# A change to a kernel

A Trainium2 kernel in raw Bass. Each change is traced through the code before it is run; then its result is given, and at the end why.

## The inputs

From the reference program:

~~~python
kernel_name = 'mk_seq_postln_d2_jaxref_r8_9c2f17'
~~~

The reference program's inputs, by name, type and shape:

~~~text
L0_attn_hidden_states: float32 [4, 512, 256]
L0_attn_Wq: float32 [2048, 256]
L0_attn_bq: float32 [2048]
L0_attn_Wk: float32 [512, 256]
L0_attn_bk: float32 [512]
L0_attn_Wv: float32 [512, 256]
L0_attn_bv: float32 [512]
L0_attn_Wo: float32 [256, 2048]
L0_ffn_select_weight: float32 [8, 256, 8]
L0_ffn_select_mean_diff: float32 [8, 256]
L0_ffn_imp_center: float32 [8]
L0_ffn_imp_slope: float32 [8]
L0_ffn_lora_update: float32 [8, 256, 8]
L0_ffn_lora_degen: float32 [8, 256, 8]
L0_ffn_bias_w: float32 [8, 256]
L0_ffn_debias_w: float32 [8, 256]
L1_attn_Wq: float32 [256, 256]
L1_attn_Wk: float32 [256, 256]
L1_attn_Wv: float32 [256, 256]
L1_attn_Wo: float32 [256, 256]
L1_attn_bo: float32 [256]
L1_ffn_G: float32 [256, 8]
L1_ffn_gate_w: float32 [8, 32, 256]
L1_ffn_up_w: float32 [8, 32, 256]
L1_ffn_down_w: float32 [8, 256, 32]
L1_ffn_lora_A: float32 [8, 16, 256]
L1_ffn_lora_B: float32 [8, 256, 16]
~~~

## The kernel

This version passes the check below. Parts that the changes do not touch are left out, as marked.

~~~python
from contextlib import ExitStack
import concourse.bass as bass
from concourse import mybir
F32 = mybir.dt.float32
F32R = mybir.dt.float32r
ALU = mybir.AluOpType
ACT = mybir.ActivationFunctionType
AX = mybir.AxisListType
P = 128
B, T, D = 4, 512, 256
KD = D // P
NT = T // P
# ... lines 13 to 19 left out
U0 = E0 * R0 + E0
Z_MIN = -85.0
H1, DH1 = 16, 16
SCALE1 = DH1 ** -0.5
ROWS_S = 3 * DH1
ROWS_ST = ROWS_S + 2
# ... lines 26 to 31 stand in the diff
WB = E1 * F1
W1 = WA + WB + E1
def tile(x, b, t):
    return x[:, NT * b + t, :] if isinstance(b, int) else x[:, bass.ds(NT * b + t, 1), :].rearrange("p o n -> p (o n)")
# ... lines 36 to 43 left out
def at_least(eng, sem, value):
    if not isinstance(value, int) or value > 0:
        eng.wait_ge(sem, value)
# ... lines 47 to 50 left out
        self.eng, self.sem, self.base, self.n = eng, sem, each * b, 0
# ... lines 52 to 66 left out
def layer0_attention(nc, a, kept):
    with ExitStack() as ctx:
        def sb(name, shape, dt=F32):
            return ctx.enter_context(nc.sbuf_tensor(name, [P] + shape, dt))
        def ps(name):
            return ctx.enter_context(nc.psum_tensor(name, [P, 512], F32))
        def sem(name):
            return ctx.enter_context(nc.semaphore(name))
        xs, stats = kept.xs, kept.stats
        wkv_hi, wkv_lo = kept.wkv[:, 0], kept.wkv[:, 1]
        wq_hi, wq_lo = sb("wq_hi", [KD, H0 * DH0], F32R), sb("wq_lo", [KD, H0 * DH0], F32R)
        wo = sb("wo0", [H0, D])
# ... lines 79 to 189 left out
        def _(pe):
            def key_value(b, t):
                tok = slice(t * P, (t + 1) * P)
# ... lines 193 to 264 left out
            def project(b, n):
# ... lines 266 to 273 left out
                for t in range(NT):
                    tok = slice(t * P, (t + 1) * P)
# ... lines 276 to 385 left out
        def _(dve):
# ... lines 387 to 431 left out
            def invert_tokens(b, half_, i):
                dve.wait_ge(den_ready, 2 * b + half_ + 1)
                tok = slice(i * T // 2, (i + 1) * T // 2)
# ... lines 435 to 512 left out
def update_attention_experts(nc, a, kept, out):
    with ExitStack() as ctx:
        def sb(name, shape, dt=F32, parts=P):
            return ctx.enter_context(nc.sbuf_tensor(name, [parts] + shape, dt))
        def sem(name):
            return ctx.enter_context(nc.semaphore(name))
        xs, stats = kept.xs, kept.stats
        ident, ones, fw, md, slope, center, rank = kept.consts.values()
# ... lines 521 to 523 left out
        wo, bo = sb("wo1", [2, D]), sb("bo", [D])
        win_hi, win_lo = sb("win_hi", [KD, W1], F32R), sb("win_lo", [KD, W1], F32R)
        down1 = sb("down1", [3, D])
# ... lines 527 to 535 left out
        hm = sb("hm", [NT, U0])
        hmT = sb("hmT", [T], parts=U0)
# ... lines 538 to 546 left out
        ctT, rsum, cx = sb("ctT", [T]), sb("rsum", [NT, 4]), sb("cx", [NT, D])
        xk = sb("xk", [2, NT, D])
        x3T_hi, x3T_lo = sb("x3T_hi", [KD, T], F32R), sb("x3T_lo", [KD, T], F32R)
        th, sg, uw = sb("th", [2, E1 * F1]), sb("sg", [E1 * F1]), sb("uw", [E1 * F1])
        hid = sb("hid", [NT, 3 * P])
        turned = sb("turned", [3, T])
        hidT = turned
# ... lines 554 to 560 left out
                  "rstd": sb(f"ln{i}_rstd", [NT])} for i in (2, 3, 4)}
        side = [ctx.enter_context(nc.psum_tensor(f"side{i}", [P, 512], F32)) for i in range(2)]
        side_k = [x[:, :].rearrange("p (k n) -> p k n", k=KD) for x in side]
        side_t = side_k
        bank_s = [ctx.enter_context(nc.psum_tensor(f"bank_s{i}", [P, 512], F32)) for i in range(2)]
        bank_st = [ctx.enter_context(nc.psum_tensor(f"bank_st{i}", [P, 512], F32)) for i in range(2)]
# ... lines 567 to 569 left out
        tile_banks = tuple(bank[:, 0:D] for bank in bank_s + bank_st)
# ... lines 571 to 576 left out
        half_ready, zeros_ready, v_ones_ready, k_ones_in = sem("half_ready"), sem("zeros_ready"), sem("v_ones_ready"), sem("k_ones_in")
        fprod_ready, fsum_done, fconst_ready = sem("fprod_ready"), sem("fsum_done"), sem("fconst_ready")
        rstd1_ready, x1_ready = sem("rstd1_ready"), sem("x1_ready")
# ... lines 580 to 582 left out
        hmT_done, hmT_ready, up_done, r2_ready = sem("hmT_done"), sem("hmT_ready"), sem("up_done"), sem("r2_ready")
        bn_ready, merge_step, var_ready, rstd_ready, shift_ready, x_ready = (
            {i: sem(f"ln{i}_{n}_ready") for i in (2, 3, 4)} for n in ("bn", "merge", "var", "rstd", "shift", "x"))
# ... lines 586 to 593 left out
        ct_ready, ctT_done, rsum_ready, cx_ready = sem("ct_ready"), sem("ctT_done"), sem("rsum_ready"), sem("cx_ready")
        wo_done, r3_ready = sem("wo_done"), sem("r3_ready")
        x3T_done, x3T_hi_ready, x3T_lo_ready = sem("x3T_done"), sem("x3T_hi_ready"), sem("x3T_lo_ready")
        up_in_done, gate_in_done = sem("up_in_done"), sem("gate_in_done")
# ... lines 598 to 606 stand in the diff
        def _(sp):
            def load_stack(b, i):
                half_, keys = divmod(i, 2)
                stack = ks if keys else qs
                base = ROW_TILE * half_
                hi_rows, lo_row = ((0, DH1), 2 * DH1) if keys else ((0, 2 * DH1), DH1)
                def rows_out(src, row):
                    sp.dma_start(stack[base + row:base + row + DH1, b % 2, :, :].bitcast(F32),
                                 src[:, i % 2, :].bitcast(F32)).then_inc(stack_in[half_], 16)
                at_least(sp, st_done, 64 * (b - 1))
                sp.wait_ge(qk_hi_ready, 4 * b + i + 1)
                for row in hi_rows:
                    rows_out(qk_hi, row)
                sp.wait_ge(qk_lo_ready, 4 * b + i + 1)
                rows_out(qk_lo, lo_row)
            def shift(b, g):
                sp.wait_ge(sh_ready, 4 * b + g + 1)
                heads = slice(4 * (g % 2), 4 * (g % 2) + 4)
                for i in range(2):
                    row = ROW_TILE * (g // 2) + ROWS_S + i
                    sp.dma_start(qs[row:row + 1, b % 2, heads, :].bitcast(F32), sh[4 * i:4 * i + 4, :].bitcast(F32)).then_inc(shift_in, 16)
# ... lines 628 to 634 stand in the diff
                    load_stack(b + 1, 0)
# ... lines 636 to 643 left out
                if b + 1 < B:
# ... lines 645 to 651 stand in the diff
                sp.dma_start(ks[row:row + 2, :, :, :].rearrange("p a h (c m) -> p (a h c) m", m=P).bitcast(F32),
                             ones_row[:, :].rearrange("p (o m) -> p o m", o=1).broadcast_to([2, H1 * NT, P]).bitcast(F32)).then_inc(k_ones_in, 16)
# ... lines 654 to 658 left out
            store(B - 2)
# ... lines 660 to 667 stand in the diff
                pool.wait_ge(var_ready[i], b + 1)
                pool.tensor_tensor(ln[i]["rstd"][:, :], ln[i]["var"][:, :], half[:, 0:NT], ALU.pow).then_inc(rstd_ready[i], 1)
                pool.wait_ge(rstd_ready[i], b + 1)
                pool.tensor_tensor(ln[i]["shift"][:, :], ln[i]["mean_neg"][:, :], ln[i]["rstd"][:, :], ALU.mult).then_inc(shift_ready[i], 1)
            def hidden_update(b):
                pool.wait_ge(gate_ready, b + 1)
                for t in range(NT):
                    pool.tensor_tensor(hm[:, t, 0:E0 * R0].rearrange("p (n r) -> p n r", r=R0),
                                       pr[:, t, E0 * S0:E0 * (S0 + R0)].rearrange("p (n r) -> p n r", r=R0),
                                       over_last(hm[:, t, E0 * R0:U0], R0), ALU.mult).then_inc(hm_ready, 1)
            def keep_x2(b):
                pool.wait_ge(x2T_done, 2 * (b + 1))
                pool.tensor_tensor(tiles(xs, b), xf[:, :, :], over_tiles(bo[:, :]), ALU.add).then_inc(x2_kept, 1)
            def body(b):
                if b + 1 < B:
                    rstd(2, b + 1)
                if b > 0:
                    rstd(3, b - 1)
                if b + 1 < B:
                    keep_x2(b + 1)
                if b > 1:
# ... lines 689 to 712 stand in the diff
        def _(pe):
            last_read = {}
            def take(bank):
                if bank in last_read:
                    pe.wait_ge(*last_read[bank])
            def turn(src, done, ready, b, i):
                pe.wait_ge(ready, NT * b + 2 * i + 2)
# ... lines 720 to 723 left out
                mm.then_inc(done, 1)
# ... lines 725 to 727 left out
            def select(b, i):
                pe.wait_ge(x1T_ready, 2 * b + i + 1)
                take(i)
                for t in range(2):
                    tok = (2 * i + t) * P
                    for k in range(KD):
                        mm = pe.matmul(side_t[i][:, t, 0:W0], x1T[:, k, tok:tok + P], fw[:, k, :], start=k == 0, stop=k == KD - 1)
                mm.then_inc(pr_done, 1)
# ... lines 736 to 746 stand in the diff
                for t in range(2):
                    tok = (2 * i + t) * P
                    mm = pe.matmul(side_t[i][:, t, :], hmT[:, tok:tok + P], down0[:, :], start=True, stop=True)
# ... lines 750 to 754 left out
            def query_key(b, i):
                pe.wait_ge(x2T_lo_ready, 2 * (b + 1))
                take(i % 2)
                first = (i % 2) * D + (i // 2) * P
# ... lines 759 to 766 left out
            def value(b, i):
                pe.wait_ge(x2T_lo_ready, 2 * (b + 1))
                take(i)
                for t in range(2):
                    tok = slice((2 * i + t) * P, (2 * i + t + 1) * P)
# ... lines 772 to 778 left out
            def heads_of(h, rows_):
                first = ROW_TILE * (h // (H1 // 2))
                return slice(first, first + rows_), h % (H1 // 2)
            def score(b, h, t):
                if h % 8 == 0 and t == 0:
                    pe.wait_ge(stack_in[h // 8], 16 * STACK_DMAS * (b + 1))
                u = 4 * h + t
                at_least(pe, max_ready, 64 * b + u - 1)
                part, slot = heads_of(h, ROWS_S)
                pe.matmul(bank_s[u % 2][:, :], qs[part, b % 2, slot, t * P:(t + 1) * P], ks[part, b % 2, slot, :],
                          start=True, stop=True).then_inc(s_done, 1)
            def turn_max(b, g):
                pe.wait_ge(nmax_lo_ready, 4 * b + g + 1)
                take("t")
                for t in range(NT):
                    mm = pe.transpose(bank_t[0:8, t * P:(t + 1) * P], nmax_parts[:, t, :].bitcast(F32), ident[:, :])
                mm.then_inc(maxT_done, 1)
                last_read["t"] = (sh_ready, 4 * b + g + 1)
            def turned_score(b, s, j):
# ... lines 798 to 802 left out
                part, slot = heads_of(h, ROWS_ST)
                pe.matmul(bank_st[u % 2][:, :], ks[part, b % 2, slot, kt * P:(kt + 1) * P], qs[part, b % 2, slot, :],
                          start=True, stop=True).then_inc(st_done, 1)
            def context(b, s):
                g, kt = divmod(s, 4)
                if s == 0:
                    pe.wait_ge(v_ready, 2 * (b + 1))
                    pe.wait_ge(v_ones_ready, 1)
# ... lines 811 to 817 left out
            def turn_context(b, g):
                pe.wait_ge(ct_ready, 4 * b + g + 1)
                take("t")
                for t in range(NT):
# ... lines 822 to 838 stand in the diff
            def route(b):
                pe.wait_ge(x3T_lo_ready, 2 * (b + 1))
                take("t")
# ... lines 842 to 853 left out
            def expert_part(b, t, cols, bank, done):
                tok = slice(t * P, (t + 1) * P)
# ... lines 856 to 860 left out
                mm.then_inc(done, 1)
            def expert_up(b, t):
                take(0)
                expert_part(b, t, slice(WA, WA + WB), side[0], up_in_done)
                last_read[0] = (uw_ready, NT * b + t + 1)
            def expert_gate(b, t):
                take(1)
                expert_part(b, t, slice(0, WA), side[1], gate_in_done)
# ... lines 869 to 904 stand in the diff
                        update(b + 1, n)
                    if n in (2, 3) and back2:
                        expert_out(b - 2, n - 2)
                    if n in (4, 5) and back:
                        out_project(b - 1, n - 4)
                    if n in (6, 7) and more:
                        turn_x2(b + 1, n - 6)
                    if n in (8, 9) and more:
                        query_key(b + 1, n - 8)
# ... lines 914 to 937 stand in the diff
                    if n in (11, 19):
# ... lines 939 to 945 stand in the diff
            pe.wait_ge(kept.consts_in, 16 * len(kept.consts))
# ... lines 947 to 956 left out
            turn_hm(0)
            for i in range(2):
                update(0, i)
            for i in range(2):
# ... lines 961 to 967 stand in the diff
            for i in range(2):
# ... lines 969 to 991 stand in the diff
            expert_gate(B - 1, 0)
            expert_up(B - 1, 0)
            turn_logits(B - 1)
            for t in range(1, NT):
                if t == NT - 1:
                    pe.wait_ge(rel_ready, B)
                expert_part(B - 1, t, slice(WA, WA + WB), last_banks[t][1], up_in_done)
# ... lines 999 to 1006 stand in the diff
                act.wait_ge(shift_ready[i], b + 1)
                for t in ts:
                    act.activation(x[:, t, :], x[:, t, :], ACT.Identity, bias=ln[i]["shift"][:, t:t + 1],
                                   scale=ln[i]["rstd"][:, t:t + 1]).then_inc(x_ready[i], 1)
            def x1T_out(b, i):
                act.wait_ge(x1T_done, 2 * b + i + 1)
                act.activation(x1T[:, :, half_tokens(i)], side_k[i], ACT.Copy).then_inc(x1T_ready, 1)
            def squares(b, ts):
                act.wait_ge(x1_ready, NT * (b + 1))
                at_least(act, hm_ready, NT * b)
                for t in ts:
                    act.activation(squared[:, t, :], xf[:, t, :], ACT.Square, accum_out=ssq[:, t:t + 1]).then_inc(ssq_ready, 1)
            def gate_exp(b):
                act.wait_ge(zc_ready, b + 1)
# ... lines 1021 to 1027 stand in the diff
            def qk_out(b, i):
                act.wait_ge(qk_done, 4 * b + i + 1)
                at_least(act, stack_in[1 - i // 2], 16 * STACK_DMAS * (b + i // 2))
                act.activation(qk_hi[:, i % 2, :], side[i % 2][:, :], ACT.Copy).then_inc(qk_hi_ready, 1)
            def value_out(b, i):
                act.wait_ge(v_ones_ready, 1)
                at_least(act, pv_done, SUBS * (b - 1))
                act.wait_ge(vp_done, 2 * b + i + 1)
                act.activation(v[:, b % 2, half_tiles(i), :, 0:DH1], side[i][:, :].rearrange("p (t h d) -> p t h d", t=2, d=DH1),
                               ACT.Copy).then_inc(v_ready, 1)
# ... lines 1038 to 1048 left out
            def context_out(b, g):
                act.wait_ge(pv_done, SUBS * b + 4 * g + 4)
                at_least(act, ctT_done, 4 * b + g)
                act.activation(ctT[:, :], bank_c[:, :], ACT.Copy).then_inc(ct_ready, 1)
            def x3T_out(b, i):
                act.wait_ge(x3T_done, 2 * b + i + 1)
                act.activation(x3T_hi[:, :, half_tokens(i)], side_k[i], ACT.Copy).then_inc(x3T_hi_ready, 1)
            def tanh(b, t, bank=side[1]):
                act.wait_ge(gate_in_done, NT * b + t + 1)
                at_least(act, sg_ready, NT * b + t - 1)
                act.activation(th[:, t % 2, :], bank[:, 0:E1 * F1], ACT.Tanh, scale=0.5).then_inc(th_ready, 1)
            def lgT_out(b):
                act.wait_ge(lgT_done, b + 1)
                act.activation(lgT, bank_t[0:E1, :], ACT.Copy).then_inc(lgT_ready, 1)
            def route_exp(b):
                act.wait_ge(rel_ready, b + 1)
# ... lines 1065 to 1078 stand in the diff
                    if n in (6, 7) and more:
                        x2T_out(b + 1, n - 6)
                    if n in (8, 9) and more:
                        qk_out(b + 1, n - 8)
                    if n in (8, 16, 24):
                        context_out(b, n // 8 - 1)
                    if n == 9 and back:
                        normalize(3, b - 1, xk[:, (b - 1) % 2])
                    if n in (10, 11) and back:
                        x3T_out(b - 1, n - 10)
# ... lines 1089 to 1117 stand in the diff
                x1T_out(0, i)
            squares(0, range(NT))
            for i, n0, n1, hi in ((0, 0, KD * 3 * D, wqkv_hi), (1, KD * 3 * D, KD * (3 * D + W1), win_hi)):
                act.wait_ge(raw_in[i], 16)
                act.activation(hi[:, :, :].rearrange("p k n -> p (k n)"), raw[:, n0:n1], ACT.Copy).then_inc(w_hi_ready, 1)
            gate_exp(0)
            hmT_out(0)
# ... lines 1125 to 1131 stand in the diff
            for i in range(2):
# ... lines 1133 to 1145 stand in the diff
            lgT_out(B - 1)
            route_exp(B - 1)
            for t in range(NT):
                tanh(B - 1, t, last_banks[t][0])
# ... lines 1150 to 1153 left out
        def _(dve):
            def normalize_x1(b, ts=range(NT)):
                at_least(dve, x2_kept, b)
                for t in ts:
                    dve.tensor_scalar(xf[:, t, :], tile(xs, b, t), tile(stats, b, t)[:, 0:1],
                                      rstd1[:, NT * b + t:NT * b + t + 1], ALU.add, ALU.mult).then_inc(x1_ready, 1)
# ... lines 1160 to 1166 left out
            def projections(b, i):
                dve.wait_ge(pr_done, 2 * b + i + 1)
                dve.tensor_tensor(pr[:, half_tiles(i), :], side_t[i][:, :, 0:W0],
                                  fconst[:, :].rearrange("p (o n) -> p o n", o=1).broadcast_to([P, 2, W0]), ALU.subtract).then_inc(pr_ready, 1)
# ... lines 1171 to 1174 left out
                dve.tensor_reduce(gt["score"][:, :, :], pr2[:, :, :].rearrange("p t (n s) -> p t n s", s=S0), AX.X, ALU.add)
# ... lines 1176 to 1183 left out
            def gate_pick(b):
# ... lines 1185 to 1192 left out
            def tile_stats(i, x, ts):
                for t in ts:
                    dve.bn_stats(ln[i]["bn"][:, t, :], x[:, t, :]).then_inc(bn_ready[i], 1)
            def merge(i, b):
                dve.wait_ge(bn_ready[i], NT * (b + 1))
                merge_stats(dve, Steps(dve, merge_step[i], MERGE_STEPS, b), ln[i]["bn"], ln[i]["tmp"],
                            by_tile(ln[i]["mean_neg"]), by_tile(ln[i]["var"])).then_inc(var_ready[i], 1)
# ... lines 1200 to 1206 left out
            def expert_stats(b, i):
                dve.wait_ge(r4_ready, 2 * b + i + 1)
                tile_stats(4, xk[:, b % 2], (2 * i, 2 * i + 1))
# ... lines 1210 to 1214 left out
            def x2T_rest(b, i):
                dve.wait_ge(x2T_hi_ready, 2 * b + i + 1)
                dve.tensor_tensor(x2T_lo[:, :, half_tokens(i)], side_k[i], x2T_hi[:, :, half_tokens(i)].bitcast(F32),
                                  ALU.subtract).then_inc(x2T_lo_ready, 1)
            def qk_rest(b, i):
                dve.wait_ge(qk_hi_ready, 4 * b + i + 1)
                dve.tensor_tensor(qk_lo[:, i % 2, :], side[i % 2][:, :], qk_hi[:, i % 2, :].bitcast(F32), ALU.subtract).then_inc(qk_lo_ready, 1)
            def maxima(b, h, ts):
                g, j = divmod(h, 4)
                for t in ts:
                    u = 4 * h + t
                    dve.wait_ge(s_done, 64 * b + u + 1)
                    dve.tensor_reduce(nmax[:, g, t, j:j + 1], bank_s[u % 2][:, :], AX.X, ALU.max, negate=True).then_inc(max_ready, 1)
            def split_maxima(b, g):
                dve.wait_ge(max_ready, 64 * b + 16 * (g + 1))
                at_least(dve, maxT_done, 4 * b + g)
                dve.tensor_copy(nmax_parts[:, :, 0:4], nmax[:, g, :, :]).then_inc(nmax_hi_ready, 1)
                dve.wait_ge(nmax_hi_ready, 4 * b + g + 1)
                dve.tensor_tensor(nmax_parts[:, :, 4:8], nmax[:, g, :, :], nmax_parts[:, :, 0:4].bitcast(F32), ALU.subtract).then_inc(nmax_lo_ready, 1)
            def context_out(b, g):
# ... lines 1235 to 1240 left out
                for t in range(NT):
                    cp = dve.tensor_tensor(cx[:, t, 4 * g * DH1:4 * (g + 1) * DH1].rearrange("p (j d) -> p j d", d=DH1),
                                           tj[:, t, :, 0:DH1], over_last(rsum[:, t, :], DH1), ALU.mult)
                cp.then_inc(cx_ready, 1)
# ... lines 1245 to 1251 stand in the diff
                dve.tensor_tensor(x3T_lo[:, :, half_tokens(i)], side_k[i], x3T_hi[:, :, half_tokens(i)].bitcast(F32),
                                  ALU.subtract).then_inc(x3T_lo_ready, 1)
            def by_expert(x):
                return x.rearrange("p (e f) -> p e f", e=E1)
            def weighted_up(b, t, bank=side[0]):
                if t == 0:
                    dve.wait_ge(w_ready, 2 * (b + 1))
                else:
                    dve.wait_ge(hid_ready, NT * b + t)
                dve.wait_ge(up_in_done, NT * b + t + 1)
                dve.tensor_tensor(by_expert(uw[:, :]), by_expert(bank[:, 0:WB]), over_last(rt["wh"][:, t, :], F1), ALU.mult).then_inc(uw_ready, 1)
            def hidden(b, t, bank=side[1]):
# ... lines 1264 to 1294 left out
                                         op0=ALU.mult, op1=ALU.mult).then_inc(w_ready, 1)
            def add_experts(b, i):
# ... lines 1297 to 1312 stand in the diff
                    if n in (1, 2) and more:
                        add_update(b + 1, n - 1)
                    if n in (3, 4) and back2:
                        add_experts(b - 2, n - 3)
                    if n in (3, 4) and more:
                        update_stats(b + 1, (0, 1) if n == 3 else (2, 3))
                    if n == 4 and more:
                        merge(2, b + 1)
                    if n in (5, 6) and back:
# ... lines 1322 to 1329 stand in the diff
                        qk_rest(b + 1, n - 9)
                    if n == 9:
                        split_maxima(b, 2)
                    if n in (10, 18, 26):
                        context_out(b, n // 8 - 1)
                    if n in (11, 12) and back:
# ... lines 1336 to 1367 stand in the diff
            for k in range(KD):
# ... lines 1369 to 1374 left out
                                     op0=ALU.mult, op1=ALU.mult).then_inc(fprod_ready, 1)
# ... lines 1376 to 1382 stand in the diff
            gate_pick(0)
# ... lines 1384 to 1389 left out
            update_stats(0, range(NT))
# ... lines 1391 to 1424 stand in the diff
            route_first(B - 1)
            route_second(B - 1)
            for t in range(NT):
# ... lines 1428 to 1438 stand in the diff
    def __init__(self, nc, ctx):
        def sb(name, shape):
            return ctx.enter_context(nc.sbuf_tensor(name, [P] + shape, F32))
        self.xs, self.stats = sb("xs", [B * NT, D]), sb("stats", [B * NT, 2])
# ... lines 1443 to 1509 left out
~~~

## The check

Each version is built for the chip and then run in the instruction-level simulator with its race detector on. The run must end, and the outputs must be finite and agree with the reference within bounds. A version can fail by a data race, a semaphore race, a deadlock, NaN or inf, wrong values, a read of memory that it has not written, or a refusal by the build. The simulator fills memory that was never written with NaN and refuses most reads of bytes that still belong to an earlier tile.

## Change 1, to the kernel above

~~~diff
--- before.py
+++ after.py
@@ -26,6 +26,8 @@
 ROW_TILE = 64
 SUBS = 16
 LEAD = 8
+FIRST_LEAD = 4
+FIRST_HALVES = 2 * (LEAD - FIRST_LEAD)
 SLOTS = 8
 E1, F1, R1 = 8, 32, 16
 WA = E1 * F1 + E1 * R1
@@ -598,9 +600,19 @@
         th_ready, uw_ready, sg_ready, hid_ready = sem("th_ready"), sem("uw_ready"), sem("sg_ready"), sem("hid_ready")
         lgT_done, lgT_ready, lg_done = sem("lgT_done"), sem("lgT_ready"), sem("lg_done")
         route_step, rel_ready, re_ready, w_ready = sem("route_step"), sem("rel_ready"), sem("re_ready"), sem("w_ready")
-        hidT_done, hidT_ready, down_done, r4_ready, stored = (
-            sem("hidT_done"), sem("hidT_ready"), sem("down_done"), sem("r4_ready"), sem("stored"))
+        hidT_done, hidT_ready, down_done, r4_ready = sem("hidT_done"), sem("hidT_ready"), sem("down_done"), sem("r4_ready")
+        down1_in, stored = sem("down1_in"), [sem("stored0"), sem("stored1")]
         STACK_DMAS = 6
+        def scores_beside(b, n, j):
+            if b == 0 and n < FIRST_HALVES:
+                first = 4 * FIRST_LEAD + 4 * n + 2 * (j % 2)
+                return [(0, first), (0, first + 1)]
+            u = 4 * (n // 2 + LEAD) + j
+            if u < 64:
+                return [(b, u)]
+            return [(b + 1, u - 64)] if b + 1 < B else []
+        def expert_half(b):
+            return 20 if b + 1 < B else 16
         CONSTS = [(down0, "down0"), (bo, "bo"), (wo, "wo1")]
         block = ctx.enter_context(nc.Block())
         @block.sync
@@ -628,7 +640,7 @@
             def store(b):
                 sp.wait_ge(x_ready[4], NT * (b + 1))
                 sp.dma_start(out.rearrange("b (c p h) d -> b p c (h d)", p=P, h=2)[b],
-                             xk[:, b % 2, :, :].rearrange("p (c h) d -> p c (h d)", h=2)).then_inc(stored, 16)
+                             xk[:, b % 2, :, :].rearrange("p (c h) d -> p c (h d)", h=2)).then_inc(stored[b % 2], 16)
             def body(b):
                 shift(b, 1)
                 if b + 1 < B:
@@ -645,7 +657,7 @@
                     shift(b + 1, 0)
             for dst, name in CONSTS:
                 sp.dma_start(whole(dst), a[name]).then_inc(consts_in, 16)
-            sp.dma_start(down1[:, :, :], a["down1"]).then_inc(stored, 16)
+            sp.dma_start(down1[:, :, :], a["down1"]).then_inc(down1_in, 16)
             sp.wait_ge(ones_row_ready, 1)
             for half_ in range(2):
                 row = ROW_TILE * half_ + ROWS_S
@@ -660,8 +672,9 @@
             for c in range(2):
                 sp.wait_ge(x_ready[4], NT * (B - 1) + 2 * (c + 1))
                 sp.dma_start(out[B - 1, c * 2 * P:(c + 1) * 2 * P].rearrange("(p h) d -> p (h d)", h=2),
-                             xk[:, (B - 1) % 2, 2 * c:2 * c + 2, :].rearrange("p h d -> p (h d)")).then_inc(stored, 16)
-            sp.wait_ge(stored, 16 * (B + 2))
+                             xk[:, (B - 1) % 2, 2 * c:2 * c + 2, :].rearrange("p h d -> p (h d)")).then_inc(stored[(B - 1) % 2], 16)
+            sp.wait_ge(stored[0], 16 * (B // 2))
+            sp.wait_ge(stored[1], 16 * (B // 2 + 1))
         @block.gpsimd
         def _(pool):
             def rstd(i, b):
@@ -689,24 +702,25 @@
                     rstd(4, b - 2)
                 if b + 2 < B:
                     hidden_update(b + 2)
+                if b + 1 == B:
+                    rstd(4, b - 1)
             pool.memset(half[:, :], -0.5).then_inc(half_ready, 1)
             pool.wait_ge(half_ready, 1)
-            for i, part in enumerate((slice(0, NT), slice(NT, B * NT))):
+            def rstd_x1(part):
                 pool.tensor_tensor(rstd1[:, part].rearrange("p (t o) -> p t o", o=1), stats[:, part, 1:2],
                                    half[:, part].rearrange("p (t o) -> p t o", o=1), ALU.pow).then_inc(rstd1_ready, 1)
-                pool.wait_ge(rstd1_ready, i + 1)
+            rstd_x1(slice(0, NT))
+            hidden_update(0)
             pool.memset(v[:, :, :, :, :], 0.0).then_inc(zeros_ready, 1)
             pool.wait_ge(zeros_ready, 1)
             pool.memset(v[:, :, :, :, DH1:DH1 + 1], 1.0).then_inc(v_ones_ready, 1)
-            pool.wait_ge(v_ones_ready, 1)
-            hidden_update(0)
+            rstd_x1(slice(NT, B * NT))
             pool.wait_ge(consts_in, 16 * len(CONSTS))
             rstd(2, 0)
             keep_x2(0)
             hidden_update(1)
             for b in range(B):
                 body(b)
-            rstd(4, B - 2)
             rstd(3, B - 1)
             rstd(4, B - 1)
         @block.tensor
@@ -736,11 +750,11 @@
                 last_read[i] = (pr_ready, 2 * b + i + 1)
             def turn_hm(b):
                 pe.wait_ge(hm_ready, NT * (b + 1))
-                take(1)
+                take(0)
                 for t in range(NT):
-                    mm = pe.transpose(side[1][0:U0, t * P:(t + 1) * P], hm[:, t, :], ident[:, :])
+                    mm = pe.transpose(side[0][0:U0, t * P:(t + 1) * P], hm[:, t, :], ident[:, :])
                 mm.then_inc(hmT_done, 1)
-                last_read[1] = (hmT_ready, b + 1)
+                last_read[0] = (hmT_ready, b + 1)
             def update(b, i):
                 pe.wait_ge(hmT_ready, b + 1)
                 take(i)
@@ -822,17 +836,21 @@
                     mm = pe.transpose(bank_t[:, t * P:(t + 1) * P], ctT[:, t * P:(t + 1) * P], ident[:, :])
                 mm.then_inc(ctT_done, 1)
                 last_read["t"] = (cx_ready, 4 * b + g + 1)
-            def out_project(b, c, to=None):
+            def out_project(b, c):
                 pe.wait_ge(cx_ready, 4 * (b + 1))
-                if to is None:
-                    take(c)
+                take(c)
                 for half_ in range(2):
                     for i in range(2):
-                        mm = pe.matmul(to[2 * c + half_] if to else side_t[c][:, half_, :], cx[:, 2 * half_ + i, c * P:(c + 1) * P], wo[:, i, :],
-                                       start=i == 0, stop=i == 1)
+                        mm = pe.matmul(side_t[c][:, half_, :], cx[:, 2 * half_ + i, c * P:(c + 1) * P], wo[:, i, :], start=i == 0, stop=i == 1)
                 mm.then_inc(wo_done, 1)
-                if to is None:
-                    last_read[c] = (r3_ready, 2 * b + c + 1)
+                last_read[c] = (r3_ready, 2 * b + c + 1)
+            def out_project_last(b):
+                pe.wait_ge(cx_ready, 4 * (b + 1))
+                for t in range(NT):
+                    c, half_ = divmod(t, 2)
+                    for i in range(2):
+                        mm = pe.matmul(tile_banks[t], cx[:, 2 * half_ + i, c * P:(c + 1) * P], wo[:, i, :], start=i == 0, stop=i == 1)
+                    mm.then_inc(wo_done, 1)
             def turn_x3(b, i):
                 turn(xk[:, b % 2], x3T_done, x_ready[3], b, i)
                 last_read[i] = (x3T_lo_ready, 2 * b + i + 1)
@@ -869,36 +887,39 @@
                 last_read[1] = (sg_ready, NT * b + t + 1)
             def turn_hidden(b, c):
                 pe.wait_ge(hid_ready, NT * (b + 1))
-                take(c % 2)
+                take((c + 1) % 2)
                 for t in range(NT):
-                    mm = pe.transpose(side[c % 2][:, t * P:(t + 1) * P], hid[:, t, c * P:(c + 1) * P], ident[:, :])
+                    mm = pe.transpose(side[(c + 1) % 2][:, t * P:(t + 1) * P], hid[:, t, c * P:(c + 1) * P], ident[:, :])
                 mm.then_inc(hidT_done, 1)
-                last_read[c % 2] = (hidT_ready, 3 * b + c + 1)
-            def expert_out(b, i, to=None):
+                last_read[(c + 1) % 2] = (hidT_ready, 3 * b + c + 1)
+            def expert_out(b, i):
+                pe.wait_ge(down1_in, 16)
                 pe.wait_ge(hidT_ready, 3 * (b + 1))
-                if to is None:
-                    take(i)
+                take(i)
                 for t in range(2):
                     tok = (2 * i + t) * P
                     for c in range(3):
-                        mm = pe.matmul(to[2 * i + t] if to else side_t[i][:, t, :], hidT[:, c, tok:tok + P], down1[:, c, :], start=c == 0, stop=c == 2)
+                        mm = pe.matmul(side_t[i][:, t, :], hidT[:, c, tok:tok + P], down1[:, c, :], start=c == 0, stop=c == 2)
                 mm.then_inc(down_done, 1)
-                if to is None:
-                    last_read[i] = (r4_ready, 2 * b + i + 1)
-            def pair(b, s, js):
-                for j in js:
-                    turned_score(b, s, j)
-                    if s + LEAD < H1:
-                        score(b, s + LEAD, j)
-                    elif b + 1 < B:
-                        score(b + 1, s + LEAD - H1, j)
+                last_read[i] = (r4_ready, 2 * b + i + 1)
+            def expert_out_last(b):
+                pe.wait_ge(hidT_ready, 3 * (b + 1))
+                for t in range(NT):
+                    for c in range(3):
+                        mm = pe.matmul(tile_banks[t], hidT[:, c, t * P:(t + 1) * P], down1[:, c, :], start=c == 0, stop=c == 2)
+                    mm.then_inc(down_done, 1)
+            def pair(b, n):
+                for j in ((2, 3) if n % 2 else (0, 1)):
+                    turned_score(b, n // 2, j)
+                    for batch, u in scores_beside(b, n, j):
+                        score(batch, u // 4, u % 4)
             def body(b):
                 more, most, back, back2 = b + 1 < B, b + 2 < B, b > 0, b > 1
+                e = expert_half(b)
                 for n in range(2 * SUBS):
-                    s = n // 2
-                    pair(b, s, (2, 3) if n % 2 else (0, 1))
-                    if n % 2 == 0 and s:
-                        context(b, s - 1)
+                    pair(b, n)
+                    if n % 2 == 0 and n:
+                        context(b, n // 2 - 1)
                     elif n == 0 and back:
                         context(b - 1, SUBS - 1)
                     if n < 2 and more:
@@ -914,24 +935,26 @@
                     if n in (10, 11) and back:
                         turn_x3(b - 1, n - 10)
                     if n in (12, 13) and more:
-                        query_key(b + 1, n - 10)
+                        value(b + 1, n - 12)
                     if n in (14, 15) and more:
-                        value(b + 1, n - 14)
+                        query_key(b + 1, n - 12)
                     if n in (16, 17) and most:
                         turn_x1(b + 2, n - 16)
-                    if n in (18, 22, 24, 26) and back:
-                        expert_up(b - 1, max(0, n // 2 - 10))
-                    if n in (19, 23, 25, 27) and back:
-                        expert_gate(b - 1, max(0, n // 2 - 10))
-                    if n in (20, 21) and most:
-                        select(b + 2, n - 20)
-                    if n in (28, 29, 30) and back:
-                        turn_hidden(b - 1, n - 28)
-                    if n == 31 and most:
+                    if n in (18, 19) and most:
+                        select(b + 2, n - 18)
+                    if n in (e, e + 2, e + 4, e + 6) and back:
+                        expert_up(b - 1, (n - e) // 2)
+                    if n in (e + 1, e + 3, e + 5, e + 7) and back:
+                        expert_gate(b - 1, (n - e) // 2)
+                    if n == 28 and most:
                         turn_hm(b + 2)
+                    if n in (e + 9, e + 10, e + 11) and back:
+                        turn_hidden(b - 1, n - e - 9)
+                    if n in (28, 29) and not more:
+                        expert_out(b - 1, n - 28)
                     if n == 1 and back:
                         turn_context(b - 1, 3)
-                    if n == 3:
+                    if n == 4:
                         turn_max(b, 1)
                     if n in (9, 17, 25):
                         turn_context(b, n // 8 - 1)
@@ -939,7 +962,7 @@
                         turn_max(b, n // 8 + 1)
                     if n == 13 and back:
                         route(b - 1)
-                    if n == 14 and back:
+                    if n == (15 if more else 14) and back:
                         turn_logits(b - 1)
                     if n == 27 and more:
                         turn_max(b + 1, 0)
@@ -961,7 +984,7 @@
                 turn_x2(0, i)
             pe.wait_ge(w_hi_ready, 2)
             pe.wait_ge(w_lo_ready, 2)
-            for i in range(4):
+            for i in range(2):
                 query_key(0, i)
             for i in range(2):
                 value(0, i)
@@ -969,23 +992,20 @@
                 turn_x1(1, i)
             for i in range(2):
                 select(1, i)
-            for h in range(LEAD):
+            for h in range(FIRST_LEAD):
                 for t in range(NT):
                     score(0, h, t)
-                if h == 3:
-                    turn_hm(1)
-                if h == 5:
-                    turn_max(0, 0)
+                if h < 2:
+                    query_key(0, 2 + h)
+            turn_hm(1)
+            turn_max(0, 0)
             pe.wait_ge(k_ones_in, 32)
             for b in range(B):
                 body(b)
             context(B - 1, SUBS - 1)
-            for i in range(2):
-                expert_out(B - 2, i)
             turn_context(B - 1, 3)
             pe.wait_ge(ct_ready, 4 * B)
-            for c in range(2):
-                out_project(B - 1, c, tile_banks)
+            out_project_last(B - 1)
             for i in range(2):
                 turn_x3(B - 1, i)
             route(B - 1)
@@ -999,8 +1019,7 @@
                 expert_part(B - 1, t, slice(0, WA), last_banks[t][0], gate_in_done)
             for c in range(3):
                 turn_hidden(B - 1, c)
-            for i in range(2):
-                expert_out(B - 1, i, tile_banks)
+            expert_out_last(B - 1)
         @block.scalar
         def _(act):
             def normalize(i, b, x, ts=range(NT)):
@@ -1021,7 +1040,7 @@
                 act.activation(gt["e"][:, :, :], gt["zc"][:, :, :], ACT.Exp, scale=-1.0).then_inc(ge_ready, 1)
             def hmT_out(b):
                 act.wait_ge(hmT_done, b + 1)
-                act.activation(hmT[:, :], side[1][0:U0, :], ACT.Copy).then_inc(hmT_ready, 1)
+                act.activation(hmT[:, :], side[0][0:U0, :], ACT.Copy).then_inc(hmT_ready, 1)
             def x2T_out(b, i):
                 act.wait_ge(x2T_done, 2 * b + i + 1)
                 act.activation(x2T_hi[:, :, half_tokens(i)], side_k[i], ACT.Copy).then_inc(x2T_hi_ready, 1)
@@ -1065,14 +1084,15 @@
                 act.activation(rt["e"][:, :, :], rt["rel"][:, :, :], ACT.Exp).then_inc(re_ready, 1)
             def hidden_out(b, c):
                 act.wait_ge(hidT_done, 3 * b + c + 1)
-                act.activation(hidT[:, c, :], side[c % 2][:, :], ACT.Copy).then_inc(hidT_ready, 1)
+                act.activation(hidT[:, c, :], side[(c + 1) % 2][:, :], ACT.Copy).then_inc(hidT_ready, 1)
             def body(b):
                 more, most, back, back2 = b + 1 < B, b + 2 < B, b > 0, b > 1
+                e = expert_half(b)
                 for n in range(2 * SUBS):
                     exponentials(b, n // 2, (2, 3) if n % 2 else (0, 1))
                     if n == 0 and back:
                         context_out(b - 1, 3)
-                    if n == 3:
+                    if n == 4:
                         shift_out(b, 1)
                     if n == 5 and more:
                         normalize(2, b + 1, xf)
@@ -1089,29 +1109,31 @@
                     if n in (11, 19):
                         shift_out(b, n // 8 + 1)
                     if n in (12, 13) and more:
-                        qk_out(b + 1, n - 10)
+                        value_out(b + 1, n - 12)
                     if n == 13 and back:
                         lgT_out(b - 1)
                     if n in (14, 15) and more:
-                        value_out(b + 1, n - 14)
+                        qk_out(b + 1, n - 12)
                     if n in (16, 17) and most:
                         x1T_out(b + 2, n - 16)
-                    if n == 16 and back:
+                    if n == (17 if more else 15) and back:
                         route_exp(b - 1)
                     if n in (17, 18) and most:
                         squares(b + 2, (0, 1) if n == 17 else (2, 3))
                     if n in (20, 21) and back2:
                         normalize(4, b - 2, xk[:, b % 2], (0, 1) if n == 20 else (2, 3))
-                    if n in (19, 23, 25, 27) and back:
-                        tanh(b - 1, max(0, n // 2 - 10))
-                    if n == 23 and most:
+                    if n in (e + 1, e + 3, e + 5, e + 7) and back:
+                        tanh(b - 1, (n - e) // 2)
+                    if n == 22 and most:
                         gate_exp(b + 2)
                     if n == 27 and more:
                         shift_out(b + 1, 0)
-                    if n in (28, 29, 30) and back:
-                        hidden_out(b - 1, n - 28)
-                    if n == 31 and most:
+                    if n == 28 and most:
                         hmT_out(b + 2)
+                    if n in (e + 9, e + 10, e + 11) and back:
+                        hidden_out(b - 1, n - e - 9)
+                    if n == 31 and not more:
+                        normalize(4, b - 1, xk[:, (b - 1) % 2])
             act.wait_ge(kept.consts_in, 16 * len(kept.consts))
             act.activation(ones_row[:, :], ones[0:2, :], ACT.Copy).then_inc(ones_row_ready, 1)
             for i in range(2):
@@ -1125,7 +1147,7 @@
             normalize(2, 0, xf)
             for i in range(2):
                 x2T_out(0, i)
-            for i in range(4):
+            for i in range(2):
                 qk_out(0, i)
             for i in range(2):
                 value_out(0, i)
@@ -1133,13 +1155,14 @@
                 x1T_out(1, i)
             squares(1, range(NT))
             gate_exp(1)
+            for i in (2, 3):
+                qk_out(0, i)
             hmT_out(1)
             shift_out(0, 0)
             act.wait_ge(w_lo_ready, 2)
             for b in range(B):
                 body(b)
             context_out(B - 1, 3)
-            normalize(4, B - 2, xk[:, B % 2])
             normalize(3, B - 1, xk[:, (B - 1) % 2])
             for i in range(2):
                 x3T_out(B - 1, i)
@@ -1245,7 +1268,7 @@
             def add_attention(b, i):
                 dve.wait_ge(wo_done, 2 * b + i + 1)
                 dve.wait_ge(x2_kept, b + 1)
-                dve.wait_ge(stored, 16 * max(b, 1))
+                at_least(dve, stored[b % 2], 16 * (b // 2))
                 dve.tensor_tensor(xk[:, b % 2, half_tiles(i), :], side_t[i], tiles(xs, b)[:, half_tiles(i), :], ALU.add).then_inc(r3_ready, 1)
             def x3T_rest(b, i):
                 dve.wait_ge(x3T_hi_ready, 2 * b + i + 1)
@@ -1297,16 +1320,16 @@
                 dve.wait_ge(down_done, 2 * b + i + 1)
                 ts = half_tiles(i)
                 dve.tensor_tensor(xk[:, b % 2, ts, :], side_t[i], xk[:, b % 2, ts, :], ALU.add).then_inc(r4_ready, 1)
-            def pair(b, s, ts):
-                if s + LEAD < H1:
-                    maxima(b, s + LEAD, ts)
-                elif b + 1 < B:
-                    maxima(b + 1, s + LEAD - H1, ts)
+            def pair(b, n):
+                for j in ((2, 3) if n % 2 else (0, 1)):
+                    for batch, u in scores_beside(b, n, j):
+                        maxima(batch, u // 4, (u % 4,))
             def body(b):
                 more, most, back, back2 = b + 1 < B, b + 2 < B, b > 0, b > 1
+                e = expert_half(b)
                 for n in range(2 * SUBS):
-                    pair(b, n // 2, (2, 3) if n % 2 else (0, 1))
-                    if n == 0:
+                    pair(b, n)
+                    if n == (0 if b else 3):
                         split_maxima(b, 1)
                     if n == 2 and back:
                         context_out(b - 1, 3)
@@ -1322,8 +1345,9 @@
                         add_attention(b - 1, n - 5)
                     if n in (6, 7) and back:
                         attention_stats(b - 1, n - 6)
-                    if n in (7, 8) and more:
-                        x2T_rest(b + 1, n - 7)
+                    if n == 7 and more:
+                        x2T_rest(b + 1, 0)
+                        x2T_rest(b + 1, 1)
                     if n == 8 and back:
                         merge(3, b - 1)
                     if n in (9, 10) and more:
@@ -1336,32 +1360,38 @@
                         x3T_rest(b - 1, n - 11)
                     if n in (11, 12) and back2:
                         expert_stats(b - 2, n - 11)
-                    if n in (13, 14) and more:
-                        qk_rest(b + 1, n - 11)
                     if n in (13, 14) and most:
                         normalize_x1(b + 2, (0, 1) if n == 13 else (2, 3))
-                    if n == 15 and back:
+                    if n == 14 and back2:
+                        merge(4, b - 2)
+                    if n in (15, 16) and more:
+                        qk_rest(b + 1, n - 13)
+                    if n == (16 if more else 15) and back:
                         route_rel(b - 1)
-                    if n == 15 and back2:
-                        merge(4, b - 2)
                     if n == 16:
                         split_maxima(b, 3)
-                    if n == 17 and back:
+                    if n == (18 if more else 16) and back:
                         route_first(b - 1)
-                    if n == 18 and back:
+                    if n == (19 if more else 17) and back:
                         route_second(b - 1)
-                    if n in (19, 23, 25, 27) and back:
-                        weighted_up(b - 1, max(0, n // 2 - 10))
-                    if n in (20, 24, 26, 28) and back:
-                        hidden(b - 1, max(0, n // 2 - 11))
-                    if n in (21, 22) and most:
-                        projections(b + 2, n - 21)
-                    if n == 22 and most:
+                    if n in (19, 20) and most:
+                        projections(b + 2, n - 19)
+                    if n == 20 and most:
                         gate_scores(b + 2)
+                    if n in (e + 1, e + 3, e + 5, e + 7) and back:
+                        weighted_up(b - 1, (n - e) // 2)
+                    if n in (e + 2, e + 4, e + 6, e + 8) and back:
+                        hidden(b - 1, (n - e) // 2 - 1)
+                    if n == 23 and most:
+                        gate_pick(b + 2)
                     if n == 25 and more:
                         split_maxima(b + 1, 0)
-                    if n == 27 and most:
-                        gate_pick(b + 2)
+                    if n in (29, 30) and not more:
+                        add_experts(b - 1, n - 29)
+                    if n == 31 and not more:
+                        expert_stats(b - 1, 0)
+                        expert_stats(b - 1, 1)
+                        merge(4, b - 1)
             dve.wait_ge(kept.consts_in, 16 * len(kept.consts))
             dve.wait_ge(rstd1_ready, 1)
             normalize_x1(0)
@@ -1376,7 +1406,6 @@
             dve.wait_ge(fsum_done, 1)
             dve.tensor_copy(fconst[:, :], bank_t[:, 0:W0]).then_inc(fconst_ready, 1)
             dve.wait_ge(fconst_ready, 1)
-            dve.wait_ge(rstd1_ready, 2)
             for i in range(2):
                 projections(0, i)
             gate_scores(0)
@@ -1391,34 +1420,38 @@
             merge(2, 0)
             for i in range(2):
                 x2T_rest(0, i)
-            for i in range(4):
+            for i in range(2):
                 qk_rest(0, i)
+            dve.wait_ge(rstd1_ready, 2)
             normalize_x1(1)
             for i in range(2):
                 projections(1, i)
             gate_scores(1)
+            maxima(0, 0, range(NT))
+            qk_rest(0, 2)
             gate_pick(1)
-            for h in range(LEAD):
+            maxima(0, 1, range(NT))
+            qk_rest(0, 3)
+            for h in range(2, FIRST_LEAD):
                 maxima(0, h, range(NT))
-                if h == 3:
-                    split_maxima(0, 0)
+            split_maxima(0, 0)
             for b in range(B):
                 body(b)
-            for i in range(2):
-                add_experts(B - 2, i)
             context_out(B - 1, 3)
             last = xk[:, (B - 1) % 2]
-            dve.wait_ge(stored, 16 * (B - 1))
+            def add_tile(t, done, base, other, ready):
+                dve.wait_ge(done, base + t + 1)
+                dve.tensor_tensor(last[:, t, :], tile_banks[t], other, ALU.add).then_inc(ready, 1)
+            def tile_stats_last(i, t, ready, base):
+                dve.wait_ge(ready, base + t + 1)
+                tile_stats(i, last, (t,))
+            at_least(dve, stored[(B - 1) % 2], 16 * ((B - 1) // 2))
             for t in range(NT):
-                dve.wait_ge(wo_done, 2 * (B - 1) + t // 2 + 1)
-                dve.tensor_tensor(last[:, t, :], tile_banks[t], tile(xs, B - 1, t), ALU.add).then_inc(r3_ready, 1)
-            for t in range(NT):
-                dve.wait_ge(r3_ready, 2 * (B - 1) + t + 1)
-                tile_stats(3, last, (t,))
+                add_tile(t, wo_done, 2 * (B - 1), tile(xs, B - 1, t), r3_ready)
+                if t:
+                    tile_stats_last(3, t - 1, r3_ready, 2 * (B - 1))
+            tile_stats_last(3, NT - 1, r3_ready, 2 * (B - 1))
             merge(3, B - 1)
-            for i in range(2):
-                expert_stats(B - 2, i)
-            merge(4, B - 2)
             for i in range(2):
                 x3T_rest(B - 1, i)
             route_rel(B - 1)
@@ -1428,11 +1461,10 @@
                 weighted_up(B - 1, t, last_banks[t][1])
                 hidden(B - 1, t, last_banks[t][0])
             for t in range(NT):
-                dve.wait_ge(down_done, 2 * (B - 1) + t // 2 + 1)
-                dve.tensor_tensor(last[:, t, :], tile_banks[t], last[:, t, :], ALU.add).then_inc(r4_ready, 1)
-            for t in range(NT):
-                dve.wait_ge(r4_ready, 2 * (B - 1) + t + 1)
-                tile_stats(4, last, (t,))
+                add_tile(t, down_done, 2 * (B - 1), last[:, t, :], r4_ready)
+                if t:
+                    tile_stats_last(4, t - 1, r4_ready, 2 * (B - 1))
+            tile_stats_last(4, NT - 1, r4_ready, 2 * (B - 1))
             merge(4, B - 1)
 class Kept:
     CONSTS = (("ident", [P]), ("ones_pp", [P]), ("fw", [KD, W0]), ("md", [KD, 2 * E0]), ("slope", [E0]), ("center", [E0]), ("rank", [E0]))
~~~

### Trace

1. Inventory, in diff order.
   - Constants FIRST_LEAD=4 and FIRST_HALVES=8.
   - `stored` becomes two semaphores plus `down1_in`. `scores_beside` and `expert_half` are new.
   - SP: stores increment `stored[b % 2]`; there are two final waits.
   - Pool: `rstd(4, b-1)` moves into the last body. `hidden_update(0)` moves ahead of the `v` memsets, and the second `rstd1` half goes behind them.
   - PE: `turn_hm` moves to side[0] and `turn_hidden` to side[(c+1)%2]. `out_project_last` and `expert_out_last` increment once per tile. Body slots are re-timed, and the prologue leads by 4 heads.
   - ACT and DVE: matching readers and slots, with the epilogue per tile.

2. Are the score indices continuous? At b=0, n=0 the calls give u=16,17 (j=0) and 18,19 (j=1); n=1 gives 20..23; n=7 gives 44..47. At n=8, `4 * (n // 2 + LEAD) + j` = 48. The prologue gives 0..15. At n=15 u is 63, and at n=16 it is (1,0). The last trip, n=31, gives u=95, so (b+1,31); body(b+1) n=0 starts at 32. PE waits `max_ready` ≥ 64b+u-1 and DVE waits `s_done` ≥ 64b+u+1, both in this one order, so bank_s[u%2] always has its reader finished. For B-1, n≥16 the list is empty on both engines.

3. Do the maxima splits come after their maxima? `split_maxima(0,1)` at n=3 needs max_ready 32, and n=3 ends with u=31: met. For b>0 at n=0, body(b-1) ended with u=31. Group 2 at n=9 needs 48: u=47 falls at n=7. Group 3 at n=16 needs 64: u=63 falls at n=15. `turn_max(b,1)` and `shift_out(b,1)` are both at n=4, behind the split. turn_max takes "t" against context_out(b-1,3) at DVE n=2.

4. Prologue deadlock check. PE runs query_key(0,0..1), value, turn_x1(1), select(1), score head 0, query_key(0,2), head 1, query_key(0,3), heads 2 and 3, turn_hm(1), turn_max.
   - query_key(0,2) takes side[0] on pr_ready 3, and DVE runs `projections(1, i)` before maxima.
   - ACT qk_out(0,2) waits stack_in[0] ≥ 96, from loads 0 and 1, which need only qk_lo_ready 2. gate_exp(1) ahead of it needs gate_scores(1), before maxima on DVE.
   - `gate_pick(1)` follows qk_rest(0,2), which needs ACT only. turn_hm(1) takes side[0] on qk_lo_ready 3. No cycle appears.
   - score(0,8,0) at n=4 waits stack_in[1] ≥ 96, fed by qk 2 and 3.

5. Does the Pool reorder starve DVE? `hidden_update(0)` waits gate_ready 1, and the second rstd_x1 comes later. DVE's `dve.wait_ge(rstd1_ready, 2)` was moved behind gate_pick(0), so DVE does not wait in a circle. The dropped Pool waits guarded no read by Pool: the second pow reads `stats`, which layer 0 wrote, and `half`, which half_ready covers. The zeros-to-ones memset keeps its `zeros_ready` wait.

6. side[0] and side[1] in a middle body (b=1, e=20).
   - Slots 6,7 turn_x2. DVE does both x2T_rest at n=7; the second needs ACT n=7, which needs PE n=7, whose scores need only maxima done before it.
   - Slots 8,9 query_key; 10,11 turn_x3; 12,13 value (take x3T_lo, DVE 11,12); 14,15 query_key 2,3 (take v_ready, ACT 12,13).
   - Slots 16,17 turn_x1 (take qk_lo_ready, DVE 15,16); 18,19 select; then up/gate pairs from 20 to 27.
   - turn_hm at 28 takes side[0] on uw_ready (DVE 27). turn_hidden at 29 takes side[1] on sg_ready (DVE 28), at 30 side[0] on hmT_ready, at 31 side[1] on hidT_ready. ACT copies from `side[0][0:U0, :]` and `side[(c + 1) % 2]`: the same banks. Every reader slot is at or just after its writer.

7. Could SP hold shift(b,2) behind load_stack(b+1,3), now that qk_rest(b+1,3) sits at DVE n=16? That would block turned_score at n=16 while DVE waits for a score issued behind it. The SP lines 636 to 643 are left out. shift(b,2) is available from ACT n=11 and the later loads only from n=14, so nothing printed demands the bad order; this stays unproved.

8. Are pr, hm and hmT overwritten early? projections(b+2) at n=19 waits pr_done. PE select follows turn_hm(b+1), which waited hm_ready 4(b+2), so Pool has finished reading pr. gate_pick(b+2) at 23 follows by the same chain, and gate_exp at ACT 22 follows gate_scores at DVE 20. hmT is rewritten only after turn_hm(b+2), behind update(b+1) on PE, where matmuls complete in program order.

9. Routing. With `more`, turn_logits is at 15, rel at 16, exp at 17, first at 18, second at 19 and weighted_up at 21. bank_t is next taken at n=17, served by DVE 16. In the last body these are 14, 15, 15, 16, 17 and weighted_up 17, where route_second stands earlier in the loop body. Satisfied.

10. Last body, e=16: ups at 16..22, gates 17..23, hidden 18..24, turn_hidden 25..27, expert_out(2) at 28,29, add_experts 29,30, then stats and merge at 31. Pool's `rstd(4, b - 1)` follows rstd(4,1), and ACT's normalize at 31 waits shift_ready[4] ≥ 3. DVE's n=31 needs nothing from later ACT work. Is ln[4] state from batch 1 still in use? ACT normalize(4,1) at 20,21 precedes hidden_out at 25, whose hidT_ready PE awaits, and DVE awaits PE: ordered.

11. Stores. stored[0] receives store(0) and store(2): 32 = 16*(4//2). stored[1] receives store(1) and two halves: 48 = 16*3. add_attention(2) waits stored[0] ≥ 16. store(2) is issued only after x_ready[4] ≥ 12, hence after that wait passed, so it cannot supply the count. The epilogue waits stored[1] ≥ 16, and the halves come after it likewise. A DMA's 16 increments arrive separately, as the Trainium skill's page "DMA: Bandwidth & Descriptors" says; one semaphore per xk slot respects that. Batches 0 and 1 need no wait, since xk is fresh, and down1 is guarded by `pe.wait_ge(down1_in, 16)` before the first expert_out.

12. Epilogue counts. wo_done is 6 before, then 7..10, and DVE waits 6+t+1. down_done has expert_out for batches 0, 1 and 2, so 6, then 7..10. r3_ready and r4_ready use the same base 6. tile_banks are four distinct banks, so PE writing tile t+1 does not meet DVE reading tile t; the Trainium skill's "PSUM — Partial Sum Buffer" page makes the collision per bank and quadrant. Before reuse, `cx_ready` 16 and `ct_ready` 16 cover DVE's and ACT's old reads. Each group is start then stop in its own bank. cx indices: t=1 gives c=0, half_=1, cx[:, 2+i, 0:P], same as before.

13. query_key(0,2..3) now reads x2T after x1T_out(1). turn_x2(1) is at body 0 n=6, later on PE, so x2T itself is intact. Whether x1T shares bytes with it is in omitted declarations. lgT or x1T sharing `turned` would still be ordered: lgT ends at n=15, x1T ends at 19, and hidT starts at 29.

14. Weighing: no printed line gives a cycle, a bad count or an unordered access. The riskiest new access is store(2) overlapping the last phase, closed by the per-slot `stored` and `at_least(dve, stored[(B - 1) % 2], ...)`. What remains is the unseen SP order of step 7 and aliasing in step 13. The forecast is a pass.

Verdict before the run: it passes the check (chance of passing: 83 in 100).

### Result

The version passed the check.

## Why change 1 passed

A near version failed with a semaphore race:

~~~text
SemaphoreRace: DVE (I-7789) waits for semaphore $244 stored >= 48, which can be met by SP (I-2796) (incremented it to 48) and also by SP (I-2798) (incremented it to 64): on hardware the wait may pass after either.
~~~

From that version to this one:

~~~diff
--- before.py
+++ after.py
@@ -601,6 +601,6 @@
         lgT_done, lgT_ready, lg_done = sem("lgT_done"), sem("lgT_ready"), sem("lg_done")
         route_step, rel_ready, re_ready, w_ready = sem("route_step"), sem("rel_ready"), sem("re_ready"), sem("w_ready")
-        hidT_done, hidT_ready, down_done, r4_ready, stored = (
-            sem("hidT_done"), sem("hidT_ready"), sem("down_done"), sem("r4_ready"), sem("stored"))
+        hidT_done, hidT_ready, down_done, r4_ready = sem("hidT_done"), sem("hidT_ready"), sem("down_done"), sem("r4_ready")
+        down1_in, stored = sem("down1_in"), [sem("stored0"), sem("stored1")]
         STACK_DMAS = 6
         def scores_beside(b, n, j):
@@ -641,5 +641,5 @@
                 sp.wait_ge(x_ready[4], NT * (b + 1))
                 sp.dma_start(out.rearrange("b (c p h) d -> b p c (h d)", p=P, h=2)[b],
-                             xk[:, b % 2, :, :].rearrange("p (c h) d -> p c (h d)", h=2)).then_inc(stored, 16)
+                             xk[:, b % 2, :, :].rearrange("p (c h) d -> p c (h d)", h=2)).then_inc(stored[b % 2], 16)
             def body(b):
                 shift(b, 1)
@@ -658,5 +658,5 @@
             for dst, name in CONSTS:
                 sp.dma_start(whole(dst), a[name]).then_inc(consts_in, 16)
-            sp.dma_start(down1[:, :, :], a["down1"]).then_inc(stored, 16)
+            sp.dma_start(down1[:, :, :], a["down1"]).then_inc(down1_in, 16)
             sp.wait_ge(ones_row_ready, 1)
             for half_ in range(2):
@@ -673,6 +673,7 @@
                 sp.wait_ge(x_ready[4], NT * (B - 1) + 2 * (c + 1))
                 sp.dma_start(out[B - 1, c * 2 * P:(c + 1) * 2 * P].rearrange("(p h) d -> p (h d)", h=2),
-                             xk[:, (B - 1) % 2, 2 * c:2 * c + 2, :].rearrange("p h d -> p (h d)")).then_inc(stored, 16)
-            sp.wait_ge(stored, 16 * (B + 2))
+                             xk[:, (B - 1) % 2, 2 * c:2 * c + 2, :].rearrange("p h d -> p (h d)")).then_inc(stored[(B - 1) % 2], 16)
+            sp.wait_ge(stored[0], 16 * (B // 2))
+            sp.wait_ge(stored[1], 16 * (B // 2 + 1))
         @block.gpsimd
         def _(pool):
@@ -893,4 +894,5 @@
                 last_read[(c + 1) % 2] = (hidT_ready, 3 * b + c + 1)
             def expert_out(b, i):
+                pe.wait_ge(down1_in, 16)
                 pe.wait_ge(hidT_ready, 3 * (b + 1))
                 take(i)
@@ -1267,5 +1269,5 @@
                 dve.wait_ge(wo_done, 2 * b + i + 1)
                 dve.wait_ge(x2_kept, b + 1)
-                dve.wait_ge(stored, 16 * max(b, 1))
+                at_least(dve, stored[b % 2], 16 * (b // 2))
                 dve.tensor_tensor(xk[:, b % 2, half_tiles(i), :], side_t[i], tiles(xs, b)[:, half_tiles(i), :], ALU.add).then_inc(r3_ready, 1)
             def x3T_rest(b, i):
@@ -1444,5 +1446,5 @@
                 dve.wait_ge(ready, base + t + 1)
                 tile_stats(i, last, (t,))
-            dve.wait_ge(stored, 16 * (B - 1))
+            at_least(dve, stored[(B - 1) % 2], 16 * ((B - 1) // 2))
             for t in range(NT):
                 add_tile(t, wo_done, 2 * (B - 1), tile(xs, B - 1, t), r3_ready)
~~~

The likeliest break was the DVE wait before `last` is overwritten for batch 3. In the near version `stored` counted `down1` (16), store(0) (32), store(1) (48) and store(2) (64), and DVE waited for 48. The message names two SP increments, to 48 and to 64, that could both meet that wait; by this count they are store(1) and store(2). The message supplies the rule: a wait must not be reachable by different unordered increments. The Trainium skill's DMA page gives the chip side: DMAs in flight on one semaphore can fill each other's count.

The old kernel had the same wait, but `merge(4, B - 2)` came after it on DVE. Hence `x_ready[4]` could not reach 12, and store(2) could not start, before the wait passed. The change moves `merge(4, b - 1)` to n=31 of the last body, ahead of the wait, and that order is lost.

`then_inc(stored[b % 2], 16)` restores a unique source. The wait is now `stored[1]` ≥ 16. Only store(1) is free to meet it, because the two batch-3 halves depend on DVE work behind the wait. In `add_attention(2)`, `stored[0]` ≥ 16 can only be store(0), since store(2) needs n=31 of that same body. `down1` has its own `down1_in`, awaited at 16.

The trace in hindsight. The forecast was right. Step 11 decided it: it counted 32 on `stored[0]` and 48 on `stored[1]`, and showed that store(2) and the batch-3 halves cannot supply the counts DVE waits for. Step 14 named store(2) overlapping the last phase as the riskiest access, which is where the near version failed. Step 7 (SP order in the omitted body) and step 13 (what `x1T` shares) rested on left-out lines, and step 4's `qk_lo_ready` 3 for `take(0)` comes from an unprinted `last_read`. The pass settles these for the simulator only; a chip was not run.

To carry over. When a re-timing moves work ahead of a wait on a semaphore shared by several DMAs, check whether a later DMA's increment was kept behind that wait only by the old position of that work. If so, and if nothing orders that increment after the ones the wait counts, the wait is ambiguous; such an order or a semaphore that only the intended slot's DMAs increment can cure it.
